# A change to a kernel

A Trainium2 kernel in raw Bass. Each change is traced through the code before it is run; then its result is given, and at the end why.

## The inputs

From the reference program:

~~~python
kernel_name = 'mk_adj_resnorm_d1_adj_256_bc86ed'
_drawn_inputs = setup_inputs
def setup_inputs(seed: int = 0):
    np.random.seed(seed)
    _w = jnp.asarray
    def _rec_inputs():
        import jax
        import jax.numpy as jnp
        _gk = jax.random.key(seed)
        x = -0.0005146 + 1 * jax.random.normal(jax.random.fold_in(_gk, 1), (8, 2048, 256), jnp.float32)
        _a = jax.random.bernoulli(jax.random.fold_in(_gk, 2), 0.00390625, (8, 2048, 2048))
        _a = jnp.logical_or(_a, jnp.swapaxes(_a, -1, -2))
        _a = jnp.logical_or(_a, jnp.eye(2048, dtype=bool))
        adj = _a.astype(jnp.int32)
        return x, adj
    x, adj = _rec_inputs()
    def _L0_gnn_setup():
        import jax, jax.numpy as jnp
        import numpy as np
        B, N, C, OUT, S = (4, 2048, 256, 256, 25)
        DENSITY = 0.008
        key = jax.random.key(seed)
        kA, kX, kW = jax.random.split(key, 3)
        A = jax.random.bernoulli(kA, DENSITY, (B, N, N)).astype(jnp.int32)
        X = jax.random.normal(kX, (B, N, C), dtype=jnp.float32)
        W = jax.random.normal(kW, (2 * C, OUT), dtype=jnp.float32) * np.float32(1.0 / np.sqrt(2 * C))
        b = jnp.zeros((OUT,), dtype=jnp.float32)
        return {'A': A, 'X': X, 'W': W, 'b': b}
    _L0_gnn_all = _L0_gnn_setup()
    _L0_gnn_in = {k: v for k, v in _L0_gnn_all.items() if k in ('W', 'b', )}
    del _L0_gnn_all
    return {
        "x": x,
        "adj": adj,
        "L0_gnn_W": _L0_gnn_in["W"],
        "L0_gnn_b": _L0_gnn_in["b"],
    }
def setup_inputs(seed=0):
    import zlib
    import numpy as np
    out = dict(_drawn_inputs(seed))
    spreads = {'L0_gnn_b': (0.0, 0.1)}
    factors = {}
    for name, (base, spread) in spreads.items():
        noise = np.random.default_rng([zlib.crc32(name.encode()), seed]).standard_normal(out[name].shape)
        drawn = base * np.exp(spread * noise) if base else spread * noise
        out[name] = jnp.asarray(drawn.astype(out[name].dtype))
    for name, factor in factors.items():
        out[name] = (out[name] * factor).astype(out[name].dtype)
    return out
~~~

## The kernel

This version passes the check below. Parts that the changes do not touch are left out, as marked.

~~~python
from contextlib import ExitStack
import concourse.bass as bass
from concourse import mybir
from concourse.alu_op_type import AluOpType as ALU
P = 128
S = 25
MADE = 36
TOP = 32
U = 4
PEELED = 3
L = 2
GB = 1
G = 10
RG = -(-G // 8)
EPS = 1e-5
BIG = 3.0e38
CODE = 64
ECAP = 64
ACT = mybir.ActivationFunctionType
F32 = mybir.dt.float32
BF16 = mybir.dt.bfloat16
I32 = mybir.dt.int32
AX_X = mybir.AxisListType.X
AX_XY = mybir.AxisListType.XY
def build(nc: bass.Bass, x: bass.AP, adj: bass.AP, w: bass.AP, bias: bass.AP, out: bass.AP):
    B, N, C = x.shape
    OUT = w.shape[1]
    NT = B * N // P
    KB = N // P
    KC = C // P
    NQ = KB // 4
    W8 = P // 8
    NW = KB * W8
    NCH = L * KB // GB // 4
    TURNS = KB // U
    LAST = NT + 8
# ... lines 37 to 39 left out
    with ExitStack() as ctx:
        def sb(name, shape, dt=F32):
            return ctx.enter_context(nc.sbuf_tensor(name, shape, dt))
        def pb(name, shape, dt=F32):
            return ctx.enter_context(nc.psum_tensor(name, shape, dt))
        def sem(name):
            return ctx.enter_context(nc.semaphore(name))
        def sems(name, n):
            return [sem(f"{name}{k}") for k in range(n)]
# ... lines 49 to 52 left out
        half = sb("half", [P, P], BF16)
        rank_bias = sb("rank_bias", [P, GB])
        left_band = sb("left_band", [P, KB + P], BF16)
        spread = sb("spread", [P, KB, P], BF16)
        in_all_row = sb("in_all_row", [P, 1], BF16)
        word_of = sb("word_of", [P, W8 + 1], BF16)
        key_base = sb("key_base", [P, KB, W8])
        bits = sb("bits", [P, 8], I32)
        idx_base = sb("idx_base", [P, NT])
        ones = sb("ones", [P, P])
        zeros = sb("zeros", [P, 1])
        eps_sb = sb("eps_sb", [P, 1])
        kept_edge = sb("kept_edge", [P, 1])
        ecap_sb = sb("ecap_sb", [P, 1])
        w_sb = sb("w_sb", [P, 2 * KC, OUT])
        bias_sb = sb("bias_sb", [1, OUT])
# ... lines 69 to 72 left out
        kept = sb("kept", [P, KB, P], BF16)
        rank = sb("rank", [P, KB, P], BF16)
        pick = sb("pick", [P, 2, L, KB, P], BF16)
        rest = sb("rest", [P, KB, P], BF16)
# ... lines 77 to 80 left out
        x_sb = sb("x_sb", [P, U, C])
        key = sb("key", [P, KB, W8])
        words = sb("words", [P, 8 * RG])
        words_i = sb("words_i", [P, 8 * RG], I32)
        shifted = sb("shifted", [P, 8 * RG, 8], I32)
        word_place = sb("word_place", [P, 8 * RG], I32)
        cand = sb("cand", [P, 8 * RG, 8])
        found = sb("found", [P, 8 * RG])
        missing = sb("missing", [P, 8 * RG])
        idx = sb("idx", [P, 2, 8 * RG], I32)
        rows = sb("rows", [P, 2, G + NCH, C])
        crowded = sb("crowded", [P, 4])
        above = sb("above", [P, 4])
        row_max = sb("row_max", [P, C])
        least = sb("least", [P, 1])
        doubt = sb("doubt", [P, 2, U])
        again = sb("again", [1, 2], I32)
        agg = sb("agg", [P, U, C])
# ... lines 99 to 101 left out
        filled = sb("filled", [P, TOP])
        idx_all = sb("idx_all", [P, TOP], I32)
# ... lines 104 to 111 left out
        scale = sb("scale", [P, 2, 2])
# ... lines 113 to 115 left out
        ORDER = ("mask0", "mask1", "hT", "row0", "row1", "row2", "row3", "group0", "group1", "group2", "group3", "y")
        bank = {name: ps_work[k % 3] for k, name in enumerate(ORDER)}
        ps_mask = [bank[f"mask{h}"][:].bitcast(BF16).rearrange("p (k r) -> p k r", k=8) for h in range(2)]
        ps_row = [bank[f"row{q}"][:].rearrange("p (k r) -> p k r", k=4) for q in range(NQ)]
        ps_group = [bank[f"group{q}"][:].rearrange("p (k r) -> p k r", k=4) for q in range(NQ)]
        ps_hT = bank["hT"][:].rearrange("p (k r) -> p k r", k=4)
        ps_y = bank["y"][:, 0:OUT]
        ps_misc = pb("ps_misc", [P, 512])
        n_words = KB * (W8 + 1)
        ps_words = ps_misc[:, 0:n_words].rearrange("p (k w) -> p k w", k=KB)
        ps_left = ps_misc[:, n_words:n_words + P]
        ps_count = ps_misc[:, n_words + P:n_words + P + 1]
        ps_again = ps_misc[0:1, n_words + P + 2:n_words + P + 2 + U]
        adj_in = sems("adj_in", 2)
# ... lines 130 to 146 left out
        pick_done = sem("pick_done")
        words_sum = sem("words_sum")
        words_read = sem("words_read")
        chunk_done = sems("chunk_done", NCH)
        chunk_max = sems("chunk_max", NCH)
        zeroed = sem("zeroed")
        idx_ready = sem("idx_ready")
# ... lines 154 to 175 left out
        dve_step = sem("dve_step")
        pool_step = sem("pool_step")
        block = ctx.enter_context(nc.Block())
        def steps(eng, step, last=LAST):
            for s in range(KB):
                step(s // U, s % U, None)
            with eng.Fori(1, B) as g:
                for u in range(U):
                    step(TURNS * g, u, g)
                with eng.Fori(1, TURNS) as k:
                    for u in range(U):
                        step(TURNS * g + k, u, None)
            for s in range(NT, last):
                step(s // U, s % U, None)
        def flat_steps(eng, step, last=LAST):
            for s in range(PEELED * U):
                step(s // U, s % U)
            with eng.Fori(PEELED, NT // U) as i:
                for u in range(U):
                    step(i, u)
            for s in range(NT, last):
                step(s // U, s % U)
        def lagged(i, u, lag):
            if isinstance(i, int):
                t = U * i + u - lag
                return divmod(t, U) if 0 <= t < NT else None
            return i + (u - lag) // U, (u - lag) % U
        def done(eng, sm, t, ago=0):
            if not isinstance(t, int) or t >= ago:
                eng.wait_ge(sm, t - ago + 1)
        def used(i, u):
            return U // 2 * i + u // 2
        @block.sync
        def _(sp):
            sp.dma_start(w_sb[:], w.rearrange("(k p) o -> p k o", p=P)).then_inc(w_in, 16)
            sp.dma_start(bias_sb[:], bias.rearrange("(a o) -> a o", a=1)).then_inc(w_in, 16)
            sp.dma_start(rows_all[:, 0:KB, :], x[0].rearrange("(k p) c -> p k c", p=P)).then_inc(first_in, 16)
            def load_adj(i, u):
                t, b = U * i + u, u % 2
                done(sp, sign_done, t, 2)
                sp.dma_start(adj_sb[:, b, :], adj_rows[bass.ds(t * P, P), :]).then_inc(adj_in[b], 16)
            def load_piece(i, u):
                t, b = U * i + u, u % 2
                done(sp, parts_done, t, 2)
                sp.dma_start(x_piece[:, b, :], x_rows[bass.ds((t + KB) * P, P), :]).then_inc(piece_in[b], 16)
            def load_x(i, u):
                t = U * i + u
                done(sp, residual_done, t, U)
                sp.dma_start(x_sb[:, u, :], x_rows[bass.ds(t * P, P), :]).then_inc(x_in[u], 16)
            def step(i, u, pieces=True):
                if lagged(i, u, 0):
                    load_adj(i, u)
                    if pieces:
                        load_piece(i, u)
                own = lagged(i, u, 6)
                if own:
                    load_x(*own)
            for s in range(PEELED * U):
                step(s // U, s % U)
            with sp.Fori(PEELED, NT // U - TURNS) as i:
                for u in range(U):
                    step(i, u)
            with sp.Fori(NT // U - TURNS, NT // U) as i:
                for u in range(U):
                    step(i, u, False)
            for s in range(NT, NT + 6):
                step(s // U, s % U, False)
        @block.gpsimd
        def _(pool):
            made = 0
            def then(ins):
                nonlocal made
                made += 1
                ins.then_inc(constants, 1)
                pool.wait_ge(constants, made)
            def select(ap, pattern, op, fill, base=0, cm=0):
                then(pool.affine_select(out=ap, in_=ap, pattern=pattern, compare_op=op, fill=fill, base=base,
                                        channel_multiplier=cm))
# ... lines 254 to 263 left out
            then(pool.memset(spread[:], -1.0))
            select(spread[:], [[-1, KB], [0, P]], ALU.is_equal, 0.0, cm=1)
            then(pool.memset(in_all_row[:], 1.0))
            select(in_all_row[:], [[0, 1]], ALU.is_equal, 0.0, base=-KB, cm=1)
            then(pool.memset(word_of[:, 0:W8], 0.0))
            then(pool.memset(word_of[:, W8:W8 + 1], 1.0))
            for k in range(8):
                select(word_of[:, 0:W8], [[-8, W8]], ALU.not_equal, float(2 ** k), base=-k, cm=1)
            for ap, pattern, base, cm in ((key_base[:], [[-256, NW]], 256 * NW, 0), (bits[:], [[1, 8]], 0, 0),
                                          (idx_base[:], [[N, B], [0, KB]], N, 0),
                                          (rank_bias[:], [[P, GB]], 1, 1)):
                then(pool.iota(ap, pattern=pattern, base=base, channel_multiplier=cm,
                               allow_small_or_imprecise_dtypes=True))
            for ap, value in ((ones[:], 1.0), (zeros[:], 0.0), (eps_sb[:], EPS), (ecap_sb[:], float(ECAP)),
                              (kept_edge[:], S - 4 * CODE - ECAP + 0.5)):
                then(pool.memset(ap, value))
            assert made == MADE, made
            def cut(i, u, k):
                t, b = U * i + u, u % 2
                n = 0
                def then(ins):
                    nonlocal n
                    n += 1
                    ins.then_inc(pool_step, 1)
                    pool.wait_ge(pool_step, n)
                pool.wait_ge(piece_in[b], 16 * (used(i, u) + 1))
# ... lines 290 to 309 left out
            def redo(i):
                pool.wait_ge(again_ready, i + 1)
                pool.sem_inc(redo_begun, 1)
                flag = pool.value_load(again[0:1, 0:1], min_val=0, max_val=U * P)
                with pool.If(flag > 0):
                    for u in range(U):
                        t = U * i + u
                        if u > 0:
                            pool.wait_ge(all_reduced, t)
                            pool.sem_inc(redo_begun, 1)
                        pool.iota(place, pattern=[[-1, N]], base=N, channel_multiplier=0,
                                  allow_small_or_imprecise_dtypes=True).then_inc(place_ready, 1)
                        pool.dma_start(score[:], adj_rows[bass.ds(t * P, P), :]).then_inc(all_adj_in, 16)
                        pool.wait_ge(all_idx_ready, t + 1)
                        pool.sem_inc(redo_begun, 1)
                        for k in range(S):
                            pool.indirect_dma_start(
                                out=rows_all[:, k, :], out_offset=None, in_=x_rows,
                                in_offset=bass.IndirectOffsetOnAxis(ap=idx_all[:, k:k + 1], axis=0),
                            ).then_inc(all_rows_in, 16)
                with pool.Else():
                    pool.inc_swdge_sem([all_adj_in], [16 * U])
                    pool.inc_swdge_sem([all_rows_in], [16 * S * U])
                pool.wait_ge(reviewed, i + 1)
            def step(i, u, k=None, g=0):
                if u == U - 1 and lagged(i, 0, U):
                    redo(i - 1)
                two = lagged(i, u, 2)
                if two:
                    gather(*two)
                if k is not None:
                    if u == 0:
                        pool.wait_ge(xp_ready, g + 1)
                    cut(i, u, k)
# ... lines 344 to 358 left out
        def _(dve):
            dve.wait_ge(constants, MADE)
            dve.tensor_scalar(rank_bias[:], rank_bias[:], 0.5, None, ALU.mult).then_inc(halves, 1)
            n = 0
            def then(ins):
                nonlocal n
                n += 1
                ins.then_inc(dve_step, 1)
                dve.wait_ge(dve_step, n)
            def fresh():
                nonlocal n
                dve.sem_clear(dve_step)
                n = 0
            first = rows_all[:, 0:KB, :]
# ... lines 373 to 380 left out
            def new_parts(g):
                dve.wait_ge(parts_done, KB * g)
                dve.wait_ge(chunk_done[NCH - 1], KB * g)
                then(dve.tensor_copy(xp[:], xp_next[:]))
                dve.sem_inc(xp_ready, 1)
                fresh()
            def selects(i, u):
                t, b = U * i + u, u % 2
                done(dve, rank_done[NQ - 1], t)
                for q in range(L):
                    dve.tensor_scalar(pick[:, b, q, :, :], rank[:], float(CODE + 1 + q), None,
                                      ALU.is_equal).then_inc(dve_step, 1)
                dve.tensor_scalar(rest[:], rank[:], float(CODE + 1 + L), None, ALU.is_ge).then_inc(dve_step, 1)
                nonlocal n
                n += L + 1
                dve.wait_ge(dve_step, n)
                dve.sem_inc(pick_done, 1)
                fresh()
            def extract(i, u):
                t, b = U * i + u, u % 2
                done(dve, words_sum, t)
                then(dve.scalar_tensor_tensor(out=key[:], in0=ps_words[:, :, 0:W8], scalar=0.0, in1=key_base[:],
                                              op0=ALU.is_gt, op1=ALU.mult))
                then(dve.tensor_tensor(key[:], ps_words[:, :, 0:W8], key[:], ALU.add))
                then(dve.tensor_reduce(crowded[:, u:u + 1], ps_words[:, :, W8], AX_X, ALU.add))
                then(dve.tensor_scalar(above[:, u:u + 1], ps_count, float(ECAP - S) - 0.5, None, ALU.is_lt))
                dve.sem_inc(words_read, 1)
                for r in range(RG):
                    eight = words[:, 8 * r:8 * r + 8]
                    then(dve.max(out=eight, in_=key[:]))
                    if r < RG - 1:
                        then(dve.match_replace(out=key[:], in_to_replace=eight, in_values=key[:], imm_value=0.0))
                then(dve.tensor_copy(words_i[:], words[:]))
                shape = (P, 8 * RG, 8)
                then(dve.tensor_tensor(shifted[:], words_i[:].unsqueeze(2).broadcast_to(shape),
                                       bits[:].unsqueeze(1).broadcast_to(shape), ALU.logical_shift_right))
                then(dve.tensor_scalar(shifted[:], shifted[:], 1, None, ALU.bitwise_and))
                then(dve.tensor_scalar(word_place[:], words_i[:], 8, 3, ALU.logical_shift_right,
                                       ALU.logical_shift_left))
                then(dve.tensor_tensor(cand[:], word_place[:].unsqueeze(2).broadcast_to(shape),
                                       bits[:].unsqueeze(1).broadcast_to(shape), ALU.subtract))
                then(dve.tensor_tensor(cand[:], cand[:], shifted[:], ALU.mult))
                for r in range(RG):
                    eight = found[:, 8 * r:8 * r + 8]
                    then(dve.max(out=eight, in_=cand[:]))
                    if r < RG - 1:
                        then(dve.match_replace(out=cand[:], in_to_replace=eight, in_values=cand[:], imm_value=0.0))
                then(dve.tensor_scalar(missing[:], found[:], 0.0, -1.0e6, ALU.is_equal, ALU.mult))
                then(dve.scalar_tensor_tensor(out=found[:], in0=found[:], scalar=idx_base[:, bass.ds(t, 1)],
                                              in1=missing[:], op0=ALU.subtract, op1=ALU.add))
                then(dve.tensor_scalar(idx[:, b, :], found[:], -1.0, None, ALU.mult))
                dve.sem_inc(idx_ready, 1)
                fresh()
            def chunk(i, u, c):
                t, b = U * i + u, u % 2
                done(dve, chunk_done[c], t)
                dve.tensor_reduce(rows[:, b, G + c, :], ps_pick[c % 2][:].rearrange("p o c -> p c o"), AX_X,
                                  ALU.max).then_inc(chunk_max[c], 1)
            def reduce(i, u):
                t, b = U * i + u, u % 2
                dve.wait_ge(rows_in[b], 16 * G * (used(i, u) + 1))
                done(dve, chunk_max[NCH - 1], t)
                done(dve, hT_sum, t, U)
                then(dve.tensor_reduce(row_max[:], rows[:, b, :, :].rearrange("p k c -> p c k"), AX_X, ALU.max))
                dve.sem_inc(reduced, 1)
                then(dve.tensor_scalar(agg[:, u, :], row_max[:], 0.0, None, ALU.max, ALU.min, accum_out=least[:]))
                then(dve.tensor_scalar(crowded[:, u:u + 1], crowded[:, u:u + 1], G + 0.5, None, ALU.is_gt))
                then(dve.scalar_tensor_tensor(out=least[:], in0=least[:], scalar=0.0, in1=above[:, u:u + 1],
                                              op0=ALU.is_le, op1=ALU.mult))
                then(dve.tensor_tensor(doubt[:, 0, u:u + 1], least[:], crowded[:, u:u + 1], ALU.max))
                if u == U - 1:
                    dve.sem_inc(doubt_ready, 1)
                fresh()
            def redo(i, u):
                t = U * i + u
                dve.wait_ge(all_adj_in, 16 * (t + 1))
                dve.wait_ge(place_ready, t + 1)
                then(dve.scalar_tensor_tensor(out=score_f, in0=score[:], scalar=0.0, in1=place,
                                              op0=ALU.not_equal, op1=ALU.mult))
                for r in range(TOP // 8):
                    eight = top[:, 8 * r:8 * r + 8]
                    then(dve.max(out=eight, in_=score_f))
                    if r < TOP // 8 - 1:
                        then(dve.match_replace(out=score_f, in_to_replace=eight, in_values=score_f, imm_value=0.0))
                then(dve.scalar_tensor_tensor(out=filled[:], in0=top[:], scalar=0.0,
                                              in1=top[:, 0:1].broadcast_to((P, TOP)),
                                              op0=ALU.is_equal, op1=ALU.mult))
                then(dve.tensor_tensor(filled[:], filled[:], top[:], ALU.add))
                then(dve.tensor_scalar(filled[:], filled[:], 1.0, -1.0, ALU.max, ALU.mult))
                then(dve.tensor_scalar(floor[:, 0:1], top[:, S:S + 1], 0.0, -BIG, ALU.is_gt, ALU.mult))
                then(dve.tensor_scalar(floor[:, 1:2], top[:, 0:1], 0.0, BIG, ALU.is_gt, ALU.mult))
                then(dve.tensor_scalar(idx_all[:], filled[:], idx_base[:, bass.ds(t, 1)], None, ALU.add))
                dve.sem_inc(all_idx_ready, 1)
                dve.wait_ge(all_rows_in, 16 * S * (t + 1))
                then(dve.tensor_reduce(row_max[:], rows_all[:].rearrange("p k c -> p c k"), AX_X, ALU.max))
                dve.sem_inc(all_reduced, 1)
                then(dve.tensor_scalar(agg[:, u, :], row_max[:], floor[:, 0:1], floor[:, 1:2], ALU.max, ALU.min))
                fresh()
            def review(i):
                dve.wait_ge(again_sum, i + 1)
                then(dve.tensor_reduce(again[:, 0:1], ps_again, AX_X, ALU.max))
                dve.sem_inc(again_ready, 1)
                flag = dve.value_load(again[0:1, 0:1], min_val=0, max_val=U * P)
                fresh()
                with dve.If(flag > 0):
                    for u in range(U):
                        redo(i, u)
                with dve.Else():
                    dve.sem_inc(place_ready, U)
                    dve.sem_inc(all_idx_ready, U)
                    dve.sem_inc(all_reduced, U)
                dve.sem_inc(reviewed, 1)
            def residual(i, u):
# ... lines 494 to 501 left out
                fresh()
            def scales(i, u):
                t, b = U * i + u, u % 2
                done(dve, std_done, t)
                then(dve.reciprocal(scale[:, b, 0:1], std[:, b:b + 1]))
                then(dve.scalar_tensor_tensor(out=scale[:, b, 1:2], in0=mv[:, b, 0:1], scalar=-1.0,
                                              in1=scale[:, b, 0:1], op0=ALU.mult, op1=ALU.mult))
                dve.sem_inc(scale_done, 1)
                fresh()
            def step(i, u, graph):
                one, two, three, eight = (lagged(i, u, k) for k in (1, 2, 3, 8))
                if graph is not None and u == 2:
                    new_parts(graph)
                if eight:
                    residual(*eight)
                if u == U - 1 and lagged(i, 0, U):
                    review(i - 1)
                if two:
                    extract(*two)
                    for c in range(NCH - 2):
                        chunk(*two, c)
                if one:
                    selects(*one)
                if two:
                    for c in range(NCH - 2, NCH):
                        chunk(*two, c)
                if three:
                    reduce(*three)
                if eight:
                    scales(*eight)
            steps(dve, step)
        @block.scalar
        def _(act):
            act.wait_ge(halves, 1)
            def signs(i, u):
                t, b = U * i + u, u % 2
                act.wait_ge(adj_in[b], 16 * (used(i, u) + 1))
                done(act, mask_t[1], t, 1)
                act.activation(sign_sb[:], adj_sb[:, b, :], ACT.Sign).then_inc(sign_done, 1)
            def masks(i, u):
                t = U * i + u
                if not isinstance(t, int) or t > 0:
                    act.wait_ge(rank_sum[NQ - 1], t)
                for h in range(2):
                    done(act, mask_t[h], t)
                    act.activation(mask[:, 8 * h:8 * h + 8, :], ps_mask[h], ACT.Square).then_inc(mask_done[h], 1)
            def lefts(i, u):
                t = U * i + u
                done(act, left_sum, t)
                act.activation(left[:], ps_left, ACT.Relu, scale=-1.0,
                               bias=ecap_sb[:, 0:1]).then_inc(left_done, 1)
            def keeps(i, u):
                t = U * i + u
                for q in range(NQ):
                    done(act, rank_sum[q], t)
                    if q == 0:
                        done(act, code_sum[NQ - 1], t, 1)
                    act.activation(kept[:, 4 * q:4 * q + 4, :], ps_row[q], ACT.Sign, scale=-1.0,
                                   bias=kept_edge[:, 0:1]).then_inc(kept_done[q], 1)
            def ranks(i, u):
                t = U * i + u
                for q in range(NQ):
                    done(act, code_sum[q], t)
                    if q == 0:
                        done(act, pick_done, t, 1)
                    for k in range(GB):
                        last = act.activation(rank[:, 4 * q + k:4 * q + 4:GB, :], ps_group[q][:, k::GB, :],
                                              ACT.Identity, bias=rank_bias[:, k:k + 1])
                        if k == GB - 1:
                            last.then_inc(rank_done[q], 1)
            def zero_rows(i, u):
                t, b = U * i + u, u % 2
                done(act, reduced, t, 2)
                act.activation(rows[:, b, 0:G, :].rearrange("p k c -> p (k c)"), zeros[:].broadcast_to((P, G * C)),
                               ACT.Copy).then_inc(zeroed, 1)
            def columns(i, u):
                t = U * i + u
                done(act, hT_sum, t)
                done(act, y_sum, t, 1)
                act.copy(hT[:], ps_hT).then_inc(hT_done, 1)
            def deviation(i, u):
                t, b = U * i + u, u % 2
                done(act, residual_done, t)
                act.activation(std[:, b:b + 1], mv[:, b, 1:2], ACT.Sqrt, bias=eps_sb[:, 0:1]).then_inc(std_done, 1)
            def normalise(i, u):
                t, b = U * i + u, u % 2
                done(act, scale_done, t)
                if not isinstance(i, int) or U * i + u >= 2:
                    act.wait_ge(out_done[b], 16 * used(i, u))
                act.activation(res[:, b, :], z[:, b, :], ACT.Identity, bias=scale[:, b, 1:2],
                               scale=scale[:, b, 0:1]).then_inc(res_done, 1)
                done(act, res_done, t)
                act.dma_start(out_rows[bass.ds(t * P, P), :], res[:, b, :]).then_inc(out_done[b], 16)
            def step(i, u):
                now, one, two, seven, eight, nine = (lagged(i, u, k) for k in (0, 1, 2, 7, 8, 9))
                if two:
                    zero_rows(*two)
                if one:
                    masks(*one)
                if eight:
                    deviation(*eight)
                if now:
                    signs(*now)
                if one:
                    lefts(*one)
                if seven:
                    columns(*seven)
                if one:
                    keeps(*one)
                    ranks(*one)
                if nine:
                    normalise(*nine)
            flat_steps(act, step, LAST + 1)
            for o in out_done:
                act.wait_ge(o, 16 * NT // 2)
        @block.tensor
        def _(pe):
            pe.wait_ge(constants, MADE)
            pe.wait_ge(w_in, 32)
            pe.wait_ge(xp_ready, 1)
            def flip(i, u):
                t = U * i + u
                done(pe, sign_done, t)
                for h in range(2):
                    done(pe, rank_done[2 + h], t, 1)
                    for k in range(8):
                        c = 8 * h + k
                        last = pe.transpose(ps_mask[h][:, k, :], sign_sb[:, c * P:(c + 1) * P], ident_h[:])
                    last.then_inc(mask_t[h], 1)
            def count_left(i, u):
                t = U * i + u
                done(pe, words_read, t, 1)
                for c in range(KB):
                    if c % 8 == 0:
                        done(pe, mask_done[c // 8], t)
                    last = pe.matmul(ps_left, left_band[:, KB - c:KB - c + P], mask[:, c, :], start=(c == 0), stop=(c == KB - 1))
                last.then_inc(left_sum, 1)
            def rank_in_row(i, u, q):
                t = U * i + u
                if q == 0:
                    done(pe, left_done, t)
                elif q == 2:
                    if not isinstance(t, int) or t >= 6:
                        pe.wait_ge(hT_done, t - 5)
                    else:
                        done(pe, rank_done[1], t, 1)
                elif q == 3:
                    done(pe, kept_done[0], t)
                pe.matmul(ps_row[q], rank_all[:], mask[:, 4 * q:4 * q + 4, :], start=True, stop=False)
                for k in range(4):
                    last = pe.matmul(ps_row[q][:, k, :], spread[:, 4 * q + k, :], left[:], start=False, stop=(k == 3))
                last.then_inc(rank_sum[q], 1)
            def rank_in_group(i, u, q):
                t = U * i + u
                done(pe, kept_done[q], t)
                if q < 3:
                    done(pe, kept_done[q + 1], t)
                else:
                    done(pe, rank_done[0], t)
                last = pe.matmul(ps_group[q], rank_kept[:], kept[:, 4 * q:4 * q + 4, :], start=True, stop=(GB == 1))
                for k in range(1, GB):
                    for j in range(k):
                        for m in range(0, 4, GB):
                            last = pe.matmul(ps_group[q][:, m + k, :], half[:], kept[:, 4 * q + m + j, :],
                                             start=False, stop=True)
                last.then_inc(code_sum[q], 1)
            def word_sums(i, u):
                t = U * i + u
                done(pe, pick_done, t)
                done(pe, left_done, t)
                for c in range(KB):
                    pe.matmul(ps_words[:, c, :], rest[:, c, :], word_of[:], start=True, stop=True)
                pe.matmul(ps_count, left[:], in_all_row[:], start=True, stop=True).then_inc(words_sum, 1)
            def picks(i, u, c):
                t, b = U * i + u, u % 2
                if c < 2:
                    done(pe, chunk_max[NCH - 2 + c], t, 1)
                else:
                    done(pe, chunk_max[c - 2], t)
                for o in range(4):
                    q, grp = divmod(4 * c + o, KB // GB)
                    for k in range(GB):
                        for part in range(3):
                            last = pe.matmul(ps_pick[c % 2][:, o, :], pick[:, b, q, GB * grp + k, :],
                                             xp[:, GB * grp + k, part, :], start=(k == 0 and part == 0),
                                             stop=(k == GB - 1 and part == 2))
                last.then_inc(chunk_done[c], 1)
            def doubts(i):
                pe.wait_ge(doubt_ready, i + 1)
                pe.matmul(ps_again, ones[:, 0:1], doubt[:, 0, :], start=True, stop=True).then_inc(again_sum, 1)
            def turn_h(i, u):
                t = U * i + u
                pe.wait_ge(x_in[u], 16 * (i + 1))
                if u == 0:
                    pe.wait_ge(reviewed, i + 1)
                done(pe, residual_done, t, 1)
                if isinstance(t, int) and t == 0:
                    pe.wait_ge(rank_done[1], 6)
                for c in range(KC):
                    pe.transpose(ps_hT[:, c, :], x_sb[:, u, c * P:(c + 1) * P], ident[:])
                for c in range(KC):
                    last = pe.transpose(ps_hT[:, KC + c, :], agg[:, u, c * P:(c + 1) * P], ident[:])
                last.then_inc(hT_sum, 1)
            def output(i, u):
                t = U * i + u
                done(pe, hT_done, t)
                if not isinstance(t, int) or t + 6 < NT:
                    pe.wait_ge(rank_done[1], t + 7)
                pe.matmul(ps_y, ones[0:1, :], bias_sb[:], start=True, stop=False)
                for c in range(2 * KC):
                    last = pe.matmul(ps_y, hT[:, c, :], w_sb[:, c, :], start=False, stop=(c == 2 * KC - 1))
                last.then_inc(y_sum, 1)
            def step(i, u, graph):
                one, two, seven = (lagged(i, u, k) for k in (1, 2, 7))
                if two:
                    if u == U - 1 and lagged(i, 0, U):
                        pe.wait_ge(again_ready, i)
                    word_sums(*two)
                if one:
                    flip(*one)
                if graph is not None and u == 2:
                    pe.wait_ge(xp_ready, graph + 1)
                for c in range(NCH):
                    eighth = 8 * c // NCH
                    if one and eighth == (0 if NCH < 8 else 1):
                        count_left(*one)
                    if seven and eighth == 2:
                        turn_h(*seven)
                    if one and eighth == (2 if NCH < 8 else 3):
                        rank_in_row(*one, 0)
                        rank_in_row(*one, 1)
                    if one and eighth == 4:
                        rank_in_row(*one, 2)
                        rank_in_row(*one, 3)
                        if NCH < 8:
                            rank_in_group(*one, 0)
                            rank_in_group(*one, 1)
                    if one and eighth == 5:
                        rank_in_group(*one, 0)
                        rank_in_group(*one, 1)
                    if one and eighth == 6:
                        rank_in_group(*one, 2)
                        rank_in_group(*one, 3)
                    if two:
                        picks(*two, c)
                if seven:
                    output(*seven)
                if u == 2 and lagged(i, 0, U):
                    doubts(i - 1)
            steps(pe, step)
_INS = ["x", "adj", "L0_gnn_W", "L0_gnn_b"]
def kernel(**inputs):
# ... lines 754 to 759 left out
    for name in _INS:
        a = _np.ascontiguousarray(inputs[name])
        arrays[f"in_{name}_dram"] = a
        args.append(nc.dram_tensor(f"in_{name}_dram", a.shape, _mybir.dt.from_np(a.dtype), kind="ExternalInput").ap())
    shape = tuple(inputs["x"].shape)
    args.append(nc.dram_tensor("out_0_dram", shape, _mybir.dt.float32, kind="ExternalOutput").ap())
# ... lines 766 to 769 left out
~~~

## The check

Each version is built for the chip and then run in the instruction-level simulator with its race detector on. The run must end, and the outputs must be finite and agree with the reference within bounds. A version can fail by a data race, a semaphore race, a deadlock, NaN or inf, wrong values, a read of memory that it has not written, or a refusal by the build. The simulator fills memory that was never written with NaN and refuses most reads of bytes that still belong to an earlier tile. The race detector takes semaphore waits and drains, with what follows from them, as order. Queue order serves between TensorE's matmuls and transposes, except in the row-tile case below; on another engine it does not order a compute instruction's write after an earlier compute instruction's read, whatever the distance. It also counts as data races, when nothing orders them, two engines on one PSUM bank and 32-partition quadrant, reads included; two matmuls from different row tiles of one tiling mode into one bank and quadrant; and two Pool instructions in which different Q7 cores both read or both write the same 16 partitions, the cores being counted from each operand's start partition. A wait on an engine's compute instruction covers its earlier compute instructions. Most reads of SBUF or PSUM bytes last written under another tensor's name are refused, padding included.

## Change 1, to the kernel above

~~~diff
--- before.py
+++ after.py
@@ -4,17 +4,19 @@
 from concourse.alu_op_type import AluOpType as ALU
 P = 128
 S = 25
-MADE = 36
+MADE = 44
 TOP = 32
 U = 4
 PEELED = 3
 L = 2
-GB = 1
-G = 10
+GB = 2
+G = 15
 RG = -(-G // 8)
 EPS = 1e-5
 BIG = 3.0e38
 CODE = 64
+FLAG_MAX = 1 << 30
+FOUND = 32768.0
 ECAP = 64
 ACT = mybir.ActivationFunctionType
 F32 = mybir.dt.float32
@@ -55,12 +57,14 @@
         left_band = sb("left_band", [P, KB + P], BF16)
         spread = sb("spread", [P, KB, P], BF16)
         in_all_row = sb("in_all_row", [P, 1], BF16)
-        word_of = sb("word_of", [P, W8 + 1], BF16)
+        word_of = sb("word_of", [P, W8], BF16)
         key_base = sb("key_base", [P, KB, W8])
-        bits = sb("bits", [P, 8], I32)
+        bit_value = sb("bit_value", [P, 8], I32)
+        bit_place = sb("bit_place", [P, 8])
         idx_base = sb("idx_base", [P, NT])
         ones = sb("ones", [P, P])
         zeros = sb("zeros", [P, 1])
+        above_edge = sb("above_edge", [P, 1])
         eps_sb = sb("eps_sb", [P, 1])
         kept_edge = sb("kept_edge", [P, 1])
         ecap_sb = sb("ecap_sb", [P, 1])
@@ -82,15 +86,13 @@
         key = sb("key", [P, KB, W8])
         words = sb("words", [P, 8 * RG])
         words_i = sb("words_i", [P, 8 * RG], I32)
-        shifted = sb("shifted", [P, 8 * RG, 8], I32)
+        bit_set = sb("bit_set", [P, 8 * RG, 8], I32)
         word_place = sb("word_place", [P, 8 * RG], I32)
         cand = sb("cand", [P, 8 * RG, 8])
-        found = sb("found", [P, 8 * RG])
-        missing = sb("missing", [P, 8 * RG])
+        found = sb("found", [P, U, 8 * RG])
         idx = sb("idx", [P, 2, 8 * RG], I32)
         rows = sb("rows", [P, 2, G + NCH, C])
-        crowded = sb("crowded", [P, 4])
-        above = sb("above", [P, 4])
+        above = sb("above", [P, U])
         row_max = sb("row_max", [P, C])
         least = sb("least", [P, 1])
         doubt = sb("doubt", [P, 2, U])
@@ -121,7 +123,7 @@
         ps_hT = bank["hT"][:].rearrange("p (k r) -> p k r", k=4)
         ps_y = bank["y"][:, 0:OUT]
         ps_misc = pb("ps_misc", [P, 512])
-        n_words = KB * (W8 + 1)
+        n_words = KB * W8
         ps_words = ps_misc[:, 0:n_words].rearrange("p (k w) -> p k w", k=KB)
         ps_left = ps_misc[:, n_words:n_words + P]
         ps_count = ps_misc[:, n_words + P:n_words + P + 1]
@@ -147,6 +149,7 @@
         pick_done = sem("pick_done")
         words_sum = sem("words_sum")
         words_read = sem("words_read")
+        above_done = sem("above_done")
         chunk_done = sems("chunk_done", NCH)
         chunk_max = sems("chunk_max", NCH)
         zeroed = sem("zeroed")
@@ -265,16 +268,16 @@
             select(spread[:], [[-1, KB], [0, P]], ALU.is_equal, 0.0, cm=1)
             then(pool.memset(in_all_row[:], 1.0))
             select(in_all_row[:], [[0, 1]], ALU.is_equal, 0.0, base=-KB, cm=1)
-            then(pool.memset(word_of[:, 0:W8], 0.0))
-            then(pool.memset(word_of[:, W8:W8 + 1], 1.0))
+            then(pool.memset(word_of[:], 0.0))
             for k in range(8):
-                select(word_of[:, 0:W8], [[-8, W8]], ALU.not_equal, float(2 ** k), base=-k, cm=1)
-            for ap, pattern, base, cm in ((key_base[:], [[-256, NW]], 256 * NW, 0), (bits[:], [[1, 8]], 0, 0),
-                                          (idx_base[:], [[N, B], [0, KB]], N, 0),
+                select(word_of[:], [[-8, W8]], ALU.not_equal, float(2 ** k), base=-k, cm=1)
+                then(pool.memset(bit_value[:, k:k + 1], 2 ** k))
+            for ap, pattern, base, cm in ((key_base[:], [[-256, NW]], 256 * NW, 0), (bit_place[:], [[1, 8]], -int(FOUND), 0),
+                                          (idx_base[:], [[N, B], [0, KB]], N + int(FOUND), 0),
                                           (rank_bias[:], [[P, GB]], 1, 1)):
                 then(pool.iota(ap, pattern=pattern, base=base, channel_multiplier=cm,
                                allow_small_or_imprecise_dtypes=True))
-            for ap, value in ((ones[:], 1.0), (zeros[:], 0.0), (eps_sb[:], EPS), (ecap_sb[:], float(ECAP)),
+            for ap, value in ((ones[:], 1.0), (zeros[:], 0.0), (eps_sb[:], EPS), (above_edge[:], float(ECAP - S)), (ecap_sb[:], float(ECAP)),
                               (kept_edge[:], S - 4 * CODE - ECAP + 0.5)):
                 then(pool.memset(ap, value))
             assert made == MADE, made
@@ -310,7 +313,7 @@
             def redo(i):
                 pool.wait_ge(again_ready, i + 1)
                 pool.sem_inc(redo_begun, 1)
-                flag = pool.value_load(again[0:1, 0:1], min_val=0, max_val=U * P)
+                flag = pool.value_load(again[0:1, 0:1], min_val=0, max_val=FLAG_MAX)
                 with pool.If(flag > 0):
                     for u in range(U):
                         t = U * i + u
@@ -365,6 +368,10 @@
                 n += 1
                 ins.then_inc(dve_step, 1)
                 dve.wait_ge(dve_step, n)
+            def free(ins):
+                nonlocal n
+                n += 1
+                ins.then_inc(dve_step, 1)
             def fresh():
                 nonlocal n
                 dve.sem_clear(dve_step)
@@ -388,22 +395,16 @@
                 t, b = U * i + u, u % 2
                 done(dve, rank_done[NQ - 1], t)
                 for q in range(L):
-                    dve.tensor_scalar(pick[:, b, q, :, :], rank[:], float(CODE + 1 + q), None,
-                                      ALU.is_equal).then_inc(dve_step, 1)
-                dve.tensor_scalar(rest[:], rank[:], float(CODE + 1 + L), None, ALU.is_ge).then_inc(dve_step, 1)
-                nonlocal n
-                n += L + 1
-                dve.wait_ge(dve_step, n)
+                    free(dve.tensor_scalar(pick[:, b, q, :, :], rank[:], float(CODE + 1 + q), None, ALU.is_equal))
+                then(dve.tensor_scalar(rest[:], rank[:], float(CODE + 1 + L), None, ALU.is_ge))
                 dve.sem_inc(pick_done, 1)
                 fresh()
             def extract(i, u):
                 t, b = U * i + u, u % 2
                 done(dve, words_sum, t)
-                then(dve.scalar_tensor_tensor(out=key[:], in0=ps_words[:, :, 0:W8], scalar=0.0, in1=key_base[:],
+                then(dve.scalar_tensor_tensor(out=key[:], in0=ps_words, scalar=0.0, in1=key_base[:],
                                               op0=ALU.is_gt, op1=ALU.mult))
-                then(dve.tensor_tensor(key[:], ps_words[:, :, 0:W8], key[:], ALU.add))
-                then(dve.tensor_reduce(crowded[:, u:u + 1], ps_words[:, :, W8], AX_X, ALU.add))
-                then(dve.tensor_scalar(above[:, u:u + 1], ps_count, float(ECAP - S) - 0.5, None, ALU.is_lt))
+                then(dve.tensor_tensor(key[:], ps_words, key[:], ALU.add))
                 dve.sem_inc(words_read, 1)
                 for r in range(RG):
                     eight = words[:, 8 * r:8 * r + 8]
@@ -412,23 +413,21 @@
                         then(dve.match_replace(out=key[:], in_to_replace=eight, in_values=key[:], imm_value=0.0))
                 then(dve.tensor_copy(words_i[:], words[:]))
                 shape = (P, 8 * RG, 8)
-                then(dve.tensor_tensor(shifted[:], words_i[:].unsqueeze(2).broadcast_to(shape),
-                                       bits[:].unsqueeze(1).broadcast_to(shape), ALU.logical_shift_right))
-                then(dve.tensor_scalar(shifted[:], shifted[:], 1, None, ALU.bitwise_and))
-                then(dve.tensor_scalar(word_place[:], words_i[:], 8, 3, ALU.logical_shift_right,
-                                       ALU.logical_shift_left))
-                then(dve.tensor_tensor(cand[:], word_place[:].unsqueeze(2).broadcast_to(shape),
-                                       bits[:].unsqueeze(1).broadcast_to(shape), ALU.subtract))
-                then(dve.tensor_tensor(cand[:], cand[:], shifted[:], ALU.mult))
+                free(dve.tensor_tensor(bit_set[:], words_i[:].unsqueeze(2).broadcast_to(shape),
+                                       bit_value[:].unsqueeze(1).broadcast_to(shape), ALU.bitwise_and))
+                then(dve.tensor_scalar(word_place[:], words_i[:], -256, None, ALU.bitwise_and))
+                then(dve.scalar_tensor_tensor(out=cand[:], in0=word_place[:].unsqueeze(2).broadcast_to(shape),
+                                              scalar=1.0 / 32.0, in1=bit_place[:].unsqueeze(1).broadcast_to(shape),
+                                              op0=ALU.mult, op1=ALU.subtract))
+                then(dve.scalar_tensor_tensor(out=cand[:], in0=bit_set[:], scalar=0.0, in1=cand[:],
+                                              op0=ALU.is_gt, op1=ALU.mult))
                 for r in range(RG):
-                    eight = found[:, 8 * r:8 * r + 8]
+                    eight = found[:, u, 8 * r:8 * r + 8]
                     then(dve.max(out=eight, in_=cand[:]))
                     if r < RG - 1:
                         then(dve.match_replace(out=cand[:], in_to_replace=eight, in_values=cand[:], imm_value=0.0))
-                then(dve.tensor_scalar(missing[:], found[:], 0.0, -1.0e6, ALU.is_equal, ALU.mult))
-                then(dve.scalar_tensor_tensor(out=found[:], in0=found[:], scalar=idx_base[:, bass.ds(t, 1)],
-                                              in1=missing[:], op0=ALU.subtract, op1=ALU.add))
-                then(dve.tensor_scalar(idx[:, b, :], found[:], -1.0, None, ALU.mult))
+                then(dve.tensor_scalar(idx[:, b, :], found[:, u, :], -1.0, idx_base[:, bass.ds(t, 1)],
+                                       ALU.mult, ALU.add))
                 dve.sem_inc(idx_ready, 1)
                 fresh()
             def chunk(i, u, c):
@@ -444,10 +443,10 @@
                 then(dve.tensor_reduce(row_max[:], rows[:, b, :, :].rearrange("p k c -> p c k"), AX_X, ALU.max))
                 dve.sem_inc(reduced, 1)
                 then(dve.tensor_scalar(agg[:, u, :], row_max[:], 0.0, None, ALU.max, ALU.min, accum_out=least[:]))
-                then(dve.tensor_scalar(crowded[:, u:u + 1], crowded[:, u:u + 1], G + 0.5, None, ALU.is_gt))
+                done(dve, above_done, t)
                 then(dve.scalar_tensor_tensor(out=least[:], in0=least[:], scalar=0.0, in1=above[:, u:u + 1],
                                               op0=ALU.is_le, op1=ALU.mult))
-                then(dve.tensor_tensor(doubt[:, 0, u:u + 1], least[:], crowded[:, u:u + 1], ALU.max))
+                then(dve.tensor_tensor(doubt[:, 0, u:u + 1], least[:], found[:, u, G:G + 1], ALU.max))
                 if u == U - 1:
                     dve.sem_inc(doubt_ready, 1)
                 fresh()
@@ -469,7 +468,7 @@
                 then(dve.tensor_scalar(filled[:], filled[:], 1.0, -1.0, ALU.max, ALU.mult))
                 then(dve.tensor_scalar(floor[:, 0:1], top[:, S:S + 1], 0.0, -BIG, ALU.is_gt, ALU.mult))
                 then(dve.tensor_scalar(floor[:, 1:2], top[:, 0:1], 0.0, BIG, ALU.is_gt, ALU.mult))
-                then(dve.tensor_scalar(idx_all[:], filled[:], idx_base[:, bass.ds(t, 1)], None, ALU.add))
+                then(dve.tensor_scalar(idx_all[:], filled[:], idx_base[:, bass.ds(t, 1)], -FOUND, ALU.add, ALU.add))
                 dve.sem_inc(all_idx_ready, 1)
                 dve.wait_ge(all_rows_in, 16 * S * (t + 1))
                 then(dve.tensor_reduce(row_max[:], rows_all[:].rearrange("p k c -> p c k"), AX_X, ALU.max))
@@ -480,7 +479,7 @@
                 dve.wait_ge(again_sum, i + 1)
                 then(dve.tensor_reduce(again[:, 0:1], ps_again, AX_X, ALU.max))
                 dve.sem_inc(again_ready, 1)
-                flag = dve.value_load(again[0:1, 0:1], min_val=0, max_val=U * P)
+                flag = dve.value_load(again[0:1, 0:1], min_val=0, max_val=FLAG_MAX)
                 fresh()
                 with dve.If(flag > 0):
                     for u in range(U):
@@ -518,17 +517,19 @@
                     review(i - 1)
                 if two:
                     extract(*two)
-                    for c in range(NCH - 2):
+                    for c in range(NCH // 2):
+                        chunk(*two, c)
+                if eight:
+                    scales(*eight)
+                if three:
+                    reduce(*three)
+                if two:
+                    for c in range(NCH // 2, NCH - 1):
                         chunk(*two, c)
                 if one:
                     selects(*one)
                 if two:
-                    for c in range(NCH - 2, NCH):
-                        chunk(*two, c)
-                if three:
-                    reduce(*three)
-                if eight:
-                    scales(*eight)
+                    chunk(*two, NCH - 1)
             steps(dve, step)
         @block.scalar
         def _(act):
@@ -569,6 +570,11 @@
                                               ACT.Identity, bias=rank_bias[:, k:k + 1])
                         if k == GB - 1:
                             last.then_inc(rank_done[q], 1)
+            def aboves(i, u):
+                t = U * i + u
+                done(act, words_sum, t)
+                act.activation(above[:, u:u + 1], ps_count, ACT.Relu, scale=-1.0,
+                               bias=above_edge[:, 0:1]).then_inc(above_done, 1)
             def zero_rows(i, u):
                 t, b = U * i + u, u % 2
                 done(act, reduced, t, 2)
@@ -595,22 +601,25 @@
             def step(i, u):
                 now, one, two, seven, eight, nine = (lagged(i, u, k) for k in (0, 1, 2, 7, 8, 9))
                 if two:
-                    zero_rows(*two)
+                    aboves(*two)
                 if one:
                     masks(*one)
                 if eight:
                     deviation(*eight)
-                if now:
-                    signs(*now)
                 if one:
                     lefts(*one)
                 if seven:
                     columns(*seven)
                 if one:
                     keeps(*one)
-                    ranks(*one)
                 if nine:
                     normalise(*nine)
+                if one:
+                    ranks(*one)
+                if now:
+                    signs(*now)
+                if one:
+                    zero_rows(*one)
             flat_steps(act, step, LAST + 1)
             for o in out_done:
                 act.wait_ge(o, 16 * NT // 2)
@@ -631,6 +640,7 @@
             def count_left(i, u):
                 t = U * i + u
                 done(pe, words_read, t, 1)
+                done(pe, above_done, t, 1)
                 for c in range(KB):
                     if c % 8 == 0:
                         done(pe, mask_done[c // 8], t)
@@ -659,11 +669,10 @@
                 else:
                     done(pe, rank_done[0], t)
                 last = pe.matmul(ps_group[q], rank_kept[:], kept[:, 4 * q:4 * q + 4, :], start=True, stop=(GB == 1))
-                for k in range(1, GB):
-                    for j in range(k):
-                        for m in range(0, 4, GB):
-                            last = pe.matmul(ps_group[q][:, m + k, :], half[:], kept[:, 4 * q + m + j, :],
-                                             start=False, stop=True)
+                more = [(m + k, m + j) for k in range(1, GB) for j in range(k) for m in range(0, 4, GB)]
+                for n, (to, of) in enumerate(more):
+                    last = pe.matmul(ps_group[q][:, to, :], half[:], kept[:, 4 * q + of, :],
+                                     start=False, stop=(n == len(more) - 1))
                 last.then_inc(code_sum[q], 1)
             def word_sums(i, u):
                 t = U * i + u
@@ -722,26 +731,18 @@
                 if graph is not None and u == 2:
                     pe.wait_ge(xp_ready, graph + 1)
                 for c in range(NCH):
-                    eighth = 8 * c // NCH
-                    if one and eighth == (0 if NCH < 8 else 1):
-                        count_left(*one)
-                    if seven and eighth == 2:
-                        turn_h(*seven)
-                    if one and eighth == (2 if NCH < 8 else 3):
-                        rank_in_row(*one, 0)
-                        rank_in_row(*one, 1)
-                    if one and eighth == 4:
-                        rank_in_row(*one, 2)
-                        rank_in_row(*one, 3)
-                        if NCH < 8:
-                            rank_in_group(*one, 0)
-                            rank_in_group(*one, 1)
-                    if one and eighth == 5:
-                        rank_in_group(*one, 0)
-                        rank_in_group(*one, 1)
-                    if one and eighth == 6:
-                        rank_in_group(*one, 2)
-                        rank_in_group(*one, 3)
+                    quarter = c * 4 // NCH if c * 4 % NCH == 0 else None
+                    if quarter == 1:
+                        if one:
+                            count_left(*one)
+                        if seven:
+                            turn_h(*seven)
+                    if quarter == 2 and one:
+                        for q in range(NQ):
+                            rank_in_row(*one, q)
+                    if quarter == 3 and one:
+                        for q in range(NQ):
+                            rank_in_group(*one, q)
                     if two:
                         picks(*two, c)
                 if seven:
~~~

### Trace

1. The diff, hunk by hunk.
- Constants: MADE 36→44, GB 1→2, G 10→15, plus FLAG_MAX and FOUND.
- Constant buffers: `word_of` loses its ninth column; `bits` becomes `bit_value` and `bit_place`; `above_edge` is new.
- Work buffers: `shifted`→`bit_set`; `found` is kept per u; `missing` and `crowded` go; `above` is [P, U].
- PSUM: n_words = KB*W8, so the `ps_misc` offsets move.
- Semaphore `above_done` is new.
- Pool constants change, and so does the `value_load` maximum in Pool and DVE.
- DVE: `free`, `selects`, `extract`, `reduce`, `redo` and the step order.
- ACT: `aboves` is new; `zero_rows`, `signs`, `ranks` and `normalise` move.
- PE: `count_left` gains a wait, `rank_in_group` gets new stop flags, and the step is regrouped by quarters.

2. Counts. The constants lose one `word_of` memset, gain eight `bit_value` memsets and one `above_edge` memset: 36−1+8+1 = 44 = MADE. NCH = 2·16/2/4 = 4. RG = 2 before and after. `rows` has 15+4 = 19 slots against 18, which is 2 KiB more per partition. The SBUF total cannot be formed because lines 69–115 are partly left out. Semaphores: `chunk_done` and `chunk_max` shrink from 8 to 4 each and one is added.

3. Do the new indices give the right row? `key` is 256(256−w)+bits. Masking with −256 and multiplying by 1/32 gives 8(256−w); subtracting `bit_place` = j−32768 gives 8(256−w)−j+32768. Then idx = −found + 2048·b+2048+32768 = 2048·b+8w+j, which is the neighbour's row. An empty slot has found = 0, so idx is at least 34816, past the 16384 rows, as the earlier −1e6 route also arranged. The gather's bound handling is left out. `redo` subtracts FOUND from the same base, so it keeps its old result. All values lie below 2^24, so fp32 is exact. `found[:, u, G:G + 1]` is column 15 of 16, written by the second `dve.max`; it is positive exactly when a sixteenth neighbour was found, so `doubt` stays a valid flag. The sum over 128 partitions stays below about 4.5 million, under FLAG_MAX.

4. Are the DVE's unwaited instructions safe? `free(bit_set)` is followed by `then(word_place)`, which waits for the total n, before `cand` reads either one. In `selects` the two `free` ops are followed by `then(rest)`, whose wait covers them before `pick_done` and `fresh`. Both `sem_clear` calls come after full waits.

5. Group ranks with GB = 2. `more` is [(1,0),(3,2)]; the start=True matmul covers the whole bank with stop=False, and the final one stops. Codes 65 and 66 are exact in bf16. `half` and `rank_kept` are built in lines left out. `picks` starts each [o] slice once and finishes it before the next start, so a cleared bank loses no open sum.

6. Can the reordered PE, DVE and ACT steps wait in a ring? At step s, PE runs `word_sums(s-2)`, `flip(s-1)`, picks 0, `count_left(s-1)`, `turn_h(s-7)`, picks 1, rows, picks 2, groups, picks 3. DVE runs `extract(s-2)`, chunks 0 and 1, `scales(s-8)`, `reduce(s-3)`, chunk 2, `selects(s-1)`, chunk 3. `reduce` needs `hT_sum` of s−7, which comes before picks 1 on PE. `selects` needs `rank_done[3]`, whose `code_sum` comes before picks 3. Picks 2 needs `chunk_max[0]`, issued earlier by DVE; picks 3 needs `chunk_max[1]`. `zero_rows(s-1)` needs `reduced` of s−3, which DVE gives in the same step without needing ACT's tail. At s = 7, `turn_h(0)` needs `reviewed` 1; DVE gives it before `extract`, and its `doubts(0)` was issued at the end of PE step 6 after `reduce(3)` in DVE step 6. No ring appears.

7. Work banks. `flip` still waits for `rank_done[2]` and `[3]`, `turn_h` for the previous residual, `rank_in_row` 2 for `hT_done` up to tile s−7, and group 3 for `rank_done[0]`. Each bank's previous reader is therefore waited for. `zero_rows(s-1)` overwrites the buffer of tile s−3 only after `reduced` ≥ s−2, which covers it.

8. `above` is now written by ACT. DVE waits `done(dve, above_done, t)` before reading it, so the SBUF side is ordered. The reuse four tiles later is behind `words_sum(t+4)`, which follows `pick_done(t+4)` on DVE, after `reduce(t)`.

9. The PSUM side of `aboves`. Where does `ps_count` lie? `ps_misc` is [P, 512] fp32: 2 KiB per partition, one bank. Columns 0–255 are `ps_words`, 256–383 `ps_left`, 384 `ps_count`, 386–389 `ps_again`. All of these share the bank and all four quadrants.

10. Who reads that bank after `words_sum`? DVE: `done(dve, words_sum, t)`, then `scalar_tensor_tensor(... in0=ps_words ...)` and `tensor_tensor(key[:], ps_words, ...)`. ACT: `done(act, words_sum, t)`, then `act.activation(above[:, u:u + 1], ps_count, ...)`. Both wait for the same increment. Tile 0 at step 2: PE raises `words_sum` to 1, and ACT's first instruction of that step and DVE's `extract(0)` are both released by it.

11. Does anything else order the two? `aboves` waits neither for `words_read` nor for any other DVE semaphore of this step. `extract` does not wait for `above_done`; that wait stands later, in `reduce`. The PE waits `done(pe, words_read, t, 1)` and `done(pe, above_done, t, 1)` in `count_left` hold PE after both reads, but do not separate the reads. ACT's previous waits on DVE semaphores concern older tiles. The pair is unordered in every step. Before the change `above` was a DVE op, so only DVE read the bank at that point. The Trainium skill's PSUM page says a ScalarE read together with a VectorE read on one bank and quadrant raises `PSUM_COLLISION`, even at disjoint columns; the check counts reads too.

12. Other ACT readers of the bank: `lefts` waits `left_sum`, and `count_left` stands behind `words_read`, so `ps_left` is ordered after DVE's `ps_words` reads. DVE's `review` read of `ps_again` precedes the next `word_sums` through `again_ready`. Only `aboves` is exposed.

13. Build legality. The integer `bitwise_and` with −256 uses an op that already ran with an immediate; a negative immediate is a small uncertainty. The `ps_count` read with `bias` and `scale` on ACT is a legal PSUM read. `extract` has one PSUM tensor input per instruction.

14. Weighing: index arithmetic, counts and waits close, and the SBUF orders hold on the printed lines. The unordered ACT and DVE reads of the `ps_misc` bank recur at every tile and start with tile 0, before any output exists. The forecast is a data race by PSUM bank conflict, with a build refusal as the remote alternative.

Verdict before the run: it fails with a data race (chance of passing: 7 in 100).

### Result

The version failed with a data race.

~~~text
PsumBankConflict: PSUM bank conflict (core 0): Activation READ(ps_misc) and the earlier DVE READ(ps_misc) both use PSUM bank 7, partitions 0-31, and nothing orders them: the earlier instruction is DVE instruction #10 and engine Activation is only synchronized with DVE instructions through #9.
Prior Instruction I-3133 : DVE TensorScalarPtr wait:S[words_sum]>=1 out=[dt.float32@key_set:[[256, 128], [1, 256]]] in=[dt.float32@ps_misc_set:[[512, 128], [1, 256]], 0, dt.float32@key_base_set:[[256, 128], [1, 256]]] op0=AluOpType.is_gt reverse0=False op1=AluOpType.mult reverse1=False apply_transpose=False is_tensor_scalar_addr=False is_scalar_tensor_tensor=True is_tensor_tensor_scan=False negate_second_output=False  update:S[dve_step]++1
Current Instruction I-6271 : ACT Activation wait:S[words_sum]>=1 out=[dt.float32@above_set:[[4, 128], [1, 1]]] in=[dt.float32@ps_misc_set+384:[[512, 128], [1, 1]], dt.float32@above_edge_set:[[1, 128], [1, 1]], -1, 0] func=ActivationFunctionType.Relu  update:S[above_done]++1
~~~

## Trying a fix

Step 11 found it: ACT's `ps_count` read (`ps_misc_set+384`) and DVE instruction #10, the `is_gt` read of `ps_words`, both wait only for `words_sum` >= 1, in bank 7. `aboves` must follow both DVE reads; `words_read` already marks their completion and implies `words_sum`.

~~~diff
--- before.py
+++ after.py
@@ -573,5 +573,5 @@
             def aboves(i, u):
                 t = U * i + u
-                done(act, words_sum, t)
+                done(act, words_read, t)
                 act.activation(above[:, u:u + 1], ps_count, ACT.Relu, scale=-1.0,
                                bias=above_edge[:, 0:1]).then_inc(above_done, 1)
~~~

`words_read` rises after `extract` has waited for both `ps_words` reads, so the ACT read follows them; `count_left` holds PE behind `above_done`. The new risk is a ring: ACT now starts step s behind DVE's `residual`, `review` and `extract`, but their printed needs come from ACT's step s-1 or earlier. Counts and space stay unchanged. Left-out waits and the still unreached integer mask remain modest risks. Chance of passing: 85 in 100.

The patched version passed the check.

The pass confirms that the wait on `words_read` closes the race and that no ring forms in the simulator; the patched version was not run on a chip. It cures the fault. ACT gives up its start beside `extract`, and `masks` now stands behind that wait. "`aboves` must follow both DVE reads" is too strong: `extract` waiting for `above_done` would also order the pair. `residual` was judged partly on left-out lines.

## Why change 1 failed

The deciding rule is the check's and that of the Trainium skill's PSUM page: two engines on one bank and 32-partition quadrant must be ordered, reads included. Before the change DVE made both reads itself, so no second engine was in the bank at that point. A run on a chip would be harmed where the reads overlap, with wrong read data.

The trace in hindsight. Steps 9 to 11 decided it: the column layout, the shared `words_sum` increment, and the missing wait in either direction.

One detail of step 1 is false: W8 is 128 // 8 = 16, so the column that `word_of` loses is its seventeenth, not its ninth; the `n_words` of step 9 is right all the same. One detail of step 9 is false: `ps_again` is `ps_misc[0:1, ...]`, one partition, so it shares the bank but lies only in the first quadrant, not in all four. The verdict does not rest on it, since `ps_words` and `ps_count` do cover all 128 partitions. Step 12's claim that only `aboves` is exposed agrees with the patched version, which changes only that wait.

The pass also settles, for build and simulator, the open doubts about the SBUF total (step 2), the negative immediate in `bitwise_and` (step 13) and the step orders of the wait ring (step 6), since the patched version keeps those lines; only the wait of `aboves` differs. Step 3's treatment of empty slots leaned on the left-out `gather`, and step 5 on the left-out setting of `half` and `rank_kept`.

To carry over. When a PSUM read moves from one engine to another, list every other view in the same bank and quadrant. Check that the moved read and the other engines' accesses there, reads and writes, are ordered by waits, directly or through another engine, not merely both placed behind the matmul that feeds them.
